# A change to a kernel

A Trainium2 kernel in raw Bass. Each change is traced through the code before it is run; then its result is given, and at the end why.

## The kernel

This version passes the check below. Parts that the changes do not touch are left out, as marked.

~~~python
from contextlib import ExitStack
import concourse.bass as bass
from concourse import mybir
ALU = mybir.AluOpType
ACT = mybir.ActivationFunctionType
F32 = mybir.dt.float32
I32 = mybir.dt.int32
U32 = mybir.dt.uint32
AX_X = mybir.AxisListType.X
P = 128
SLOTS = 8
STATIC = 4
CHUNK = 64
RING = 6
BIN = 63
SEARCH = 198
MASKED = -1.0e30
EPS = 1e-5
SLOPE = 0.2
class Steps:
    def __init__(self, eng, sem, base=0):
        self.eng, self.sem, self.base, self.n = eng, sem, base, 0
    def did(self, ins):
        ins.then_inc(self.sem, 1)
        self.n += 1
    def wait(self, back=0):
        if self.n - back > 0 or not isinstance(self.base, int):
            self.eng.wait_ge(self.sem, self.base + (self.n - back))
def bc(ap, axis, n):
    ap = ap.unsqueeze(axis)
    shape = list(ap.shape)
    shape[axis] = n
    return ap.to_broadcast(shape)
# ... lines 34 to 38 left out
    for _ in range(3):
# ... lines 40 to 47 left out
def shift_steps(nc, st, out, block, diff, half, bits, width):
    src, bufs = block, (half, block, out)
    for i, by in enumerate((4, 2, 1)):
        n = width + by - 1
        dst = bufs[i][:, :, 0:n]
        st.did(nc.vector.tensor_tensor(diff[:, :, 0:n], src[:, :, by:by + n], src[:, :, 0:n], ALU.subtract))
        st.wait()
        st.did(nc.vector.tensor_tensor(diff[:, :, 0:n], diff[:, :, 0:n], bc(bits[i], 2, n), ALU.mult))
        st.wait()
        st.did(nc.vector.tensor_tensor(dst, diff[:, :, 0:n], src[:, :, 0:n], ALU.add))
        st.wait()
        src = bufs[i]
def build(nc, x, src, dst, etype, conv, attn_l, attn_r, h_bias, gate_w, gate_b, W1, b1, W2, b2, out):
    N, D = x.shape
    E = src.shape[0]
    R, H, _, HD = conv.shape
    NE, _, HID = W1.shape
    KD, KH = D // P, HID // P
    HC = HD + 1
    AGG = H * HC
    ROW = AGG + H
    TN = 125
    T = N // TN
    J = N // TN
    EJ = E // TN
    W = -(-N // P)
    LAST = N - (W - 1) * P
    NF = E // SEARCH
    BW = CHUNK + SLOTS
    NB = E // SLOTS + 2
    NB += -NB % 16
    GN = NB * SLOTS + BW
    NBINS = BIN + 1
    assert TN * T == N and TN * EJ == E and EJ % SEARCH == 0 and D == H * HD and R * H == 32
    table = nc.dram_tensor("table", (N * R, ROW), F32).ap()
    node_tab = nc.dram_tensor("node_tab", (N, D + R * H), F32).ap()
    first_d = nc.dram_tensor("first_d", (NF,), F32).ap()
    edge_row = nc.dram_tensor("edge_row", (GN,), F32)
# ... lines 86 to 92 stand in the diff
    with ctx:
        def sb(name, shape, dt=F32, stack=ctx):
            return stack.enter_context(nc.sbuf_tensor(name, shape, dt))
        ident = sb("ident", [P, P])
# ... lines 97 to 103 stand in the diff
def phase1(nc, sb, sem, env):
    (x, src, dst, etype, conv, attn_l, attn_r, h_bias, table, node_tab, first_d, edge_row, blocks, start_d,
     ranked, nb_d, ident, idx_all, typ_all, rank_sb, nb_row, slot_id) = (env[k] for k in (
# ... lines 107 to 109 left out
    N, D, E, R, H, HD, KD, HC, AGG, ROW, TN, T, J, EJ, W, NF, BW, NB, GN, NBINS = (env[k] for k in (
        "N", "D", "E", "R", "H", "HD", "KD", "HC", "AGG", "ROW", "TN", "T", "J", "EJ", "W", "NF", "BW", "NB", "GN",
        "NBINS"))
    RH = R * H
    FEAT = R * D
    BANK = 512
# ... lines 116 to 121 left out
    with ctx:
        def t(name, shape, dt=F32):
            return sb(name, shape, dt, ctx)
# ... lines 125 to 159 left out
        hot = scratch[0:TN, 0:NBINS * J].rearrange("p (b j) -> p b j", b=NBINS)
        run = t("run", [TN, NBINS, J])
# ... lines 162 to 173 left out
        dchunk = wide[0:TN, 0:J * SEARCH].bitcast(I32).rearrange("p (j e) -> p j e", j=J)
        blk, half, diff = (wide[:, i * W * BW:(i + 1) * W * BW].rearrange("p (w k) -> p w k", w=W) for i in range(3))
        zero_f = t("zero_f", [1, GN - E])
# ... lines 177 to 183 stand in the diff
        off_ps = ctx.enter_context(nc.psum_tensor("off_ps", [P, BANK], F32))
        x_in = [sem(f"x_in{g}") for g in range(T // GT)]
# ... lines 186 to 195 left out
        blk_ok, blk_in, nb_ok, nb_out, nb_in = (sem(n) for n in ("blk_ok", "blk_in", "nb_ok", "nb_out", "nb_in"))
# ... lines 197 to 205 left out
        def _(sp):
# ... lines 207 to 223 left out
            sp.dma_start(flat_rows[0:E].rearrange("(p e) -> p e", **flat), erow[:]).then_inc(erow_out, 16)
            sp.dma_start(flat_rows[E:GN].rearrange("(p e) -> p e", p=1), zero_f[:]).then_inc(erow_out, 16)
            sp.wait_ge(erow_out, 32)
            sp.dma_start(blocks, bass.AP(edge_row, 0, [[SLOTS, NB], [1, BW]])).then_inc(blocks_out, 16)
# ... lines 228 to 232 left out
            sp.dma_start(ranked[N:W * P, :], zeros[0:PAD, :]).then_inc(zero_out, 16)
            sp.wait_ge(zero_out, 16)
            sp.wait_ge(ranked_out, 16 * J)
# ... lines 236 to 244 stand in the diff
                sp.wait_ge(xb_ok, g + 1)
                sp.dma_start(node_tab.rearrange("(t p) d -> p t d", p=TN)[:, g * GT:(g + 1) * GT, 0:D],
# ... lines 247 to 253 left out
        def _(pool):
# ... lines 255 to 257 left out
            g.memset(edges_end[:], float(E)).then_inc(pool_const, 1)
            g.memset(ident[:], 0.0).then_inc(ident0, 1)
# ... lines 260 to 267 left out
            g.iota(slot_i[:], pattern=[[1, CHUNK]], base=0, channel_multiplier=0).then_inc(pool_const, 1)
            pool.wait_ge(chunk_ok, 1)
            for j in range(J):
                g.indirect_dma_start(dchunk[:, j, :], None, dst.rearrange("(c e) -> c e", e=SEARCH),
                                     bass.IndirectOffsetOnAxis(chunk_u[:, j:j + 1], 0)).then_inc(chunk_in[j // 10], 16)
# ... lines 273 to 279 left out
            for w in range(W):
                g.indirect_dma_start(blk[:, w, :], None, blocks,
                                     bass.IndirectOffsetOnAxis(blk_u[:, w:w + 1], 0)).then_inc(blk_in, 16)
            pool.wait_ge(blk_in, 16 * W)
        @block.vector
        def _(dve):
            v = nc.vector
            st = Steps(dve, dstep)
            def go(ins):
                st.did(ins)
                st.wait()
            go(v.memset(ones[:], 1.0))
            for i in range(2):
                for h in range(H):
                    v.memset(stage[i][:, :, h * HC + HD:h * HC + HD + 1], 1.0).then_inc(ones_ok, 1)
# ... lines 295 to 297 left out
            v.scalar_tensor_tensor(out=erow[:], in0=src_sb[:], scalar=float(R), in1=typ_sb[:], op0=ALU.mult,
                                   op1=ALU.add).then_inc(erow_ok, 1)
# ... lines 300 to 320 left out
            dve.sem_inc(wa_ok, 1)
# ... lines 322 to 340 left out
            v.scalar_tensor_tensor(out=start[:], in0=cnt[:], scalar=float(SEARCH), in1=inner[:], op0=ALU.mult,
                                   op1=ALU.add).then_inc(start_ok, 1)
# ... lines 343 to 351 left out
            v.tensor_tensor(bin_cnt[:], run[:, :, J - 1], bin_st[:], ALU.subtract).then_inc(bins_ok, 1)
# ... lines 353 to 364 left out
            def residual(g):
                dve.wait_ge(xn_ok, (g + 1) * GT)
                s = slice(g * GT, (g + 1) * GT)
                v.tensor_tensor(x_all[:, s, :], x_all[:, s, :], bc(hb[:], 1, GT), ALU.add).then_inc(xb_ok, 1)
            residual(0)
            residual(1)
# ... lines 371 to 378 stand in the diff
            go(v.tensor_copy(deg_r[:], rank_sb[:, :, 2]))
            dve.wait_ge(blk_in, 16 * W)
            shift_steps(nc, st, typ_all[:], blk, diff, half, [bit_f[:, i, :] for i in range(3)], CHUNK)
# ... lines 382 to 390 left out
        def _(act):
# ... lines 392 to 396 left out
            def normalize(i, par):
                act.wait_ge(norm_ok, i // GT + 1)
                a.activation(xn[par][:], x_all[:, bass.ds(i, 1), :].rearrange("p o d -> p (o d)"), ACT.Identity,
                             bias=nmr[:, bass.ds(i, 1)], scale=rstd[:, bass.ds(i, 1)]).then_inc(xn_ok, 1)
# ... lines 401 to 405 left out
            def evacuate(i, par, pair, ahead):
# ... lines 407 to 410 left out
                for b in range(FB):
# ... lines 412 to 414 left out
                    a.copy(stage[par][:, b * RB:(b + 1) * RB, 0:AGG].rearrange("p r (h c) -> p r h c", h=H)[:, :, :, 0:HD],
                           feat_ps[b][0:TN, :].rearrange("p (r h d) -> p r h d", r=RB, h=H)).then_inc(feat_free[b], 1)
# ... lines 417 to 429 left out
            act.wait_ge(ones_ok, 2 * H)
# ... lines 431 to 438 left out
        def _(pe):
            m = nc.tensor
            def transposes(i, par):
# ... lines 442 to 444 left out
                for k in range(KD):
                    last = m.transpose(tr_ps[par][:, k * TN:(k + 1) * TN], xn[par][:, k * P:(k + 1) * P],
                                       ident[0:TN, 0:TN])
                last.then_inc(tr_ok, 1)
            def products(i, par, ahead=True):
                pe.wait_ge(xnT_ok, i + 1)
                for b in range(FB):
# ... lines 452 to 455 left out
                    for k in range(KD):
                        last = m.matmul(feat_ps[b][0:TN, :], xnT[par][:, k, :], wc[:, k, b * BANK:(b + 1) * BANK],
                                        start=(k == 0), stop=(k == KD - 1))
                    last.then_inc(feat_ok, 1)
# ... lines 460 to 462 left out
                for k in range(KD):
                    last = m.matmul(score_ps[0:TN, 0:2 * RH], xnT[par][:, k, :], wa[:, k, :], start=(k == 0),
                                    stop=(k == KD - 1))
                last.then_inc(score_ok, 1)
# ... lines 467 to 483 left out
def phase2(nc, sb, sem, env):
    (W1, b1, W2, b2, gate_w, gate_b, out, table, node_tab, blocks, ident, idx_all, typ_all, rank_sb, nb_row,
     slot_id) = (env[k] for k in (
         "W1", "b1", "W2", "b2", "gate_w", "gate_b", "out", "table", "node_tab", "blocks", "ident", "idx_all",
         "typ_all", "rank_sb", "nb_row", "slot_id"))
    N, D, E, R, H, HD, HC, AGG, ROW, W, LAST, BW, NE, HID, KD, KH = (env[k] for k in (
        "N", "D", "E", "R", "H", "HD", "HC", "AGG", "ROW", "W", "LAST", "BW", "NE", "HID", "KD", "KH"))
# ... lines 491 to 502 stand in the diff
    b2s = sb("b2s", [NE, D])
    gw = sb("gw", [P, KD, NE])
    gb = sb("gb", [P, NE])
    idx_st = [sb(f"idx_st{i}", [P, CHUNK + 1], U32) for i in range(2)]
    node_row = [sb(f"node_row{i}", [P, D + RH]) for i in range(2)]
    xo = [sb(f"xo{i}", [P, D]) for i in range(2)]
# ... lines 509 to 524 stand in the diff
    hn = sb("hn", [P, D])
# ... lines 526 to 532 left out
    hT = [sb(f"hT{i}", [P, KH, P]) for i in range(2)]
# ... lines 534 to 549 left out
    xbit_i = sb("xbit_i", [P, 3], I32)
# ... lines 551 to 557 stand in the diff
    xdeg = sb("xdeg", [P, 1])
    xmask = sb("xmask", [P, CHUNK])
    def bank(name):
        return env["ctx"].enter_context(nc.psum_tensor(name, [P, 512], F32))
    hid_ps = [bank(f"hid_ps{i}") for i in range(2)]
    y_ps = [bank(f"y_ps{i}") for i in range(2)]
    agg_ps, gate_ps, zt_ps = bank("agg_ps"), bank("gate_ps"), bank("zt_ps")
    b2_ps = zt_ps[:, 256:256 + D]
    cwt_ps = gate_ps[0:NE, 128:256]
# ... lines 567 to 589 stand in the diff
    def windows(eng, window):
# ... lines 591 to 595 left out
    def alone(eng, passed):
        eng.sem_inc(passed, 1)
# ... lines 598 to 615 stand in the diff
                return
            with eng.If(left > s):
# ... lines 618 to 626 left out
    def _(sp):
        w1_v = W1.rearrange("e (k p) n -> p e k n", p=P)
        w2_v = W2.rearrange("e (k p) n -> p e k n", p=P)
        for e in range(NE):
            sp.dma_start(w1[:, e], w1_v[:, e]).then_inc(w_in, 16)
            sp.dma_start(w2[:, e], w2_v[:, e]).then_inc(w_in2, 16)
        bt = Batches(sp, "sp")
        uses = [sp.alloc_register(f"uses{i}") for i in range(2)]
# ... lines 635 to 649 stand in the diff
    @block.gpsimd
    def _(pool):
        q = nc.gpsimd
        q.memset(er9[:], MASKED).then_inc(const_ok, 1)
# ... lines 654 to 671 stand in the diff
            q.indirect_dma_start(node_row[par][:], None, node_tab,
# ... lines 673 to 689 stand in the diff
                pool.wait_ge(xblk_ok, n)
                alone(pool, pool_passed)
                q.indirect_dma_start(xraw[:, 0, :], None, blocks,
                                     bass.IndirectOffsetOnAxis(xblk[:], 0)).then_inc(xblk_in, 16)
# ... lines 694 to 701 left out
        for i in range(2):
            pool.wait_ge(out_done[i], 16 * (W // 2))
    @block.vector
    def _(dve):
        v = nc.vector
        bt = Batches(dve, "dve")
        chunks = dve.alloc_register("dve_chunks")
        dve.reg_mov(chunks, 0)
        def stage(w, par):
            v.tensor_copy(idx_st[par][:, 0:CHUNK], idx_all[:, bass.ds(w, 1), :].rearrange("p o k -> p (o k)")
                          ).then_inc(stage_step, 1)
            dve.wait_ge(stage_step, w + 1)
            v.tensor_copy(idx_st[par][:, CHUNK:CHUNK + 1],
                          rank_sb[:, bass.ds(w, 1), 0]).then_inc(idx_staged, 1)
        def begin(w, par, half):
            st = Steps(dve, begin_step, w * N_BEGIN)
# ... lines 718 to 777 stand in the diff
            st.did(v.tensor_tensor(hn[:].rearrange("p (h d) -> p h d", h=H), acc[:, :, 0:HD], bc(r4[:], 2, HD),
                                   ALU.mult))
            st.wait()
            after(dve, out_done[par], half * 16)
            st.did(v.tensor_tensor(xo[par][:], hn[:], node_row[par][:, 0:D], ALU.add))
            st.wait()
            st.did(v.bn_stats(st6[:], xo[par][:]))
            st.wait()
            alone(dve, dve_passed)
            st.did(v.bn_aggr(mv2[:], st6[:]))
            st.wait()
            st.did(v.tensor_scalar(varp[:], mv2[:, 1:2], EPS, None, ALU.add))
            st.wait()
            rsqrt_steps(nc, st, rstd2[:], varp[:], tmp1[:])
            assert st.n == N_POST, st.n
            v.tensor_scalar(z[:], xo[par][:], mv2[:, 0:1], rstd2[:, 0:1], ALU.subtract, ALU.mult).then_inc(z_ok, 1)
        def gate_in_steps(u):
            st = Steps(dve, gate_step, u * N_GATE)
            dve.wait_ge(logit_ok, u + 1)
            st.did(v.tensor_tensor(lg[:], gate_ps[:, 0:NE], gb[:], ALU.add))
            st.wait()
            alone(dve, dve_passed)
            st.did(v.max(mx8[:], lg[:]))
            st.wait()
            v.tensor_scalar(nm[:], mx8[:, 0:1], -0.5, None, ALU.mult).then_inc(gate_in, 1)
            alone(dve, dve_passed)
            st.did(v.max_index(ix8[:], mx8[:], lg[:]))
            st.wait()
            st.did(v.tensor_copy(ixf[:], ix8[:, 0:2]))
            return st
        def gate_out_steps(u, st):
            dve.wait_ge(gden_ok, u + 1)
            st.did(v.reciprocal(gp[:], gden[:]))
            st.wait()
            st.did(v.tensor_scalar(gp[:], gp[:], 2.0, -1.0, ALU.mult, ALU.add))
            st.wait()
            st.did(v.tensor_reduce(gsum[:], gp[:], AX_X, ALU.add))
            st.wait()
            st.did(v.reciprocal(gsum[:], gsum[:]))
            st.did(v.tensor_scalar(gmask[:], slot_id[:, 0:NE], ixf[:, 0:1], None, ALU.is_equal))
            st.wait()
            st.did(v.scalar_tensor_tensor(out=gmask[:], in0=slot_id[:, 0:NE], scalar=ixf[:, 1:2], in1=gmask[:],
                                          op0=ALU.is_equal, op1=ALU.add))
            st.wait()
            st.did(v.tensor_scalar(gp[:], gp[:], gsum[:, 0:1], None, ALU.mult))
            st.wait()
            assert st.n == N_GATE, st.n
            v.tensor_tensor(cw[:], gp[:], gmask[:], ALU.mult).then_inc(cw_ok, 1)
        def mix_start(u, par):
            st = Steps(dve, mix_step, u * N_MIX)
            dve.wait_ge(cw_ok, u + 1)
            dve.wait_ge(z_ok, u + 1)
            dve.wait_ge(b2_ok, u + 1)
            st.did(v.tensor_tensor(xo[par][:], xo[par][:], b2_ps, ALU.add))
            return st
        def mix(u, par, p, st):
            dve.wait_ge(w2_ok, u * NE + 2 * p + 2)
            for e in (2 * p, 2 * p + 1):
                st.wait()
                st.did(v.scalar_tensor_tensor(out=xo[par][:], in0=y_ps[p % 2][:, (e % 2) * D:(e % 2 + 1) * D],
                                              scalar=cw[:, e:e + 1], in1=xo[par][:], op0=ALU.mult, op1=ALU.add))
            st.wait()
            dve.sem_inc(y_used, 1)
        def finish(u, par, st):
            assert st.n == N_MIX
            v.tensor_copy(oid[par][:], rank_sb[:, bass.ds(u, 1), 0]).then_inc(out_ok, 1)
        def further_chunk(w):
# ... lines 845 to 847 left out
            def go(ins):
                st.did(ins)
                st.wait()
# ... lines 851 to 855 left out
            dve.sem_inc(xblk_ok, 1)
            for i, by in enumerate((4, 2, 1)):
                go(v.tensor_scalar(xbit_i[:, i:i + 1], xst_i[:], by, None, ALU.bitwise_and))
            go(v.tensor_copy(xbit[:, :, 0], xbit_i[:]))
# ... lines 860 to 866 stand in the diff
            go(v.tensor_scalar(xmask[:], slot_id[:], xdeg[:, 0:1], None, ALU.is_ge))
            go(v.scalar_tensor_tensor(out=typ_cur[:], in0=xmask[:], scalar=float(R), in1=xlow[:], op0=ALU.mult,
                                      op1=ALU.add))
            go(v.tensor_scalar(typ_cur[:], typ_cur[:], float(R), None, ALU.min))
# ... lines 871 to 907 stand in the diff
                          par)
# ... lines 909 to 916 stand in the diff
        u = W - 1
        gate_out_steps(u, gate_in_steps(u))
        st = mix_start(u, 1)
# ... lines 920 to 923 left out
    def _(act):
# ... lines 925 to 927 left out
        act.dma_start(b2s[:], b2).then_inc(const_in, 16)
# ... lines 929 to 939 stand in the diff
        def gate_den(u):
            act.wait_ge(gate_in, u + 1)
# ... lines 942 to 987 stand in the diff
        t = nc.tensor
        bt = Batches(pe, "pe")
        def z_turn(u):
            pe.wait_ge(z_ok, u + 1)
            for k in range(KD):
                last = t.transpose(zt_ps[:, k * P:(k + 1) * P], z[:, k * P:(k + 1) * P], ident[:])
            last.then_inc(ztr_ok, 1)
            pe.wait_ge(zT_ok, u + 1)
# ... lines 996 to 1002 stand in the diff
                    for k in range(KD):
# ... lines 1004 to 1009 stand in the diff
                for k in range(KH):
                    last = t.matmul(y_ps[p % 2][:, (e % 2) * D:(e % 2 + 1) * D], hT[e % 2][:, k, :], w2[:, e, k, :],
                                    start=(k == 0), stop=(k == KH - 1))
                last.then_inc(w2_ok, 1)
        def cw_turn(u):
            pe.wait_ge(cw_ok, u + 1)
            t.transpose(cwt_ps, cw[:], ident[:]).then_inc(cwt_ok, 1)
# ... lines 1017 to 1047 stand in the diff
        pe.wait_ge(w_in2, 16 * NE)
        windows(pe, window)
# ... lines 1050 to 1060 stand in the diff
    import numpy as _np
    import concourse.bacc as _bacc
# ... lines 1063 to 1074 left out
~~~

## The check

Each version is built for the chip and then run in the instruction-level simulator with its race detector on. The run must end, and the outputs must be finite and agree with the reference within bounds. A version can fail by a data race, a semaphore race, a deadlock, NaN or inf, wrong values, a read of memory that it has not written, or a refusal by the build. The simulator fills memory that was never written with NaN and refuses most reads of bytes that still belong to an earlier tile.

## Change 1, to the kernel above

~~~diff
--- before.py
+++ after.py
@@ -86,7 +86,7 @@
     blocks = nc.dram_tensor("blocks", (NB, BW), F32).ap()
     start_d = nc.dram_tensor("start_d", (N + 1,), F32).ap()
     ranked = nc.dram_tensor("ranked", (W * P, 4), I32).ap()
-    nb_d = nc.dram_tensor("nb_d", (W,), I32).ap()
+    nb_d = nc.dram_tensor("nb_d", (W, 2), I32).ap()
     ctx = ExitStack()
     def sem(name):
         return ctx.enter_context(nc.semaphore(name))
@@ -97,7 +97,7 @@
         idx_all = sb("idx_all", [P, W, CHUNK], U32)
         typ_all = sb("typ_all", [P, W, CHUNK])
         rank_sb = sb("rank_sb", [P, W, 4], I32)
-        nb_row = sb("nb_row", [1, W], I32)
+        nb_row = sb("nb_row", [1, 2 * W], I32)
         slot_id = sb("slot_id", [P, CHUNK])
         phase1(nc, sb, sem, locals())
         phase2(nc, sb, sem, locals())
@@ -177,7 +177,7 @@
         deg_r = t("deg_r", [P, W])
         rank_w = t("rank_w", [W, P, 4], I32)
         mx = t("mx", [W, 1])
-        nb_i = t("nb_i", [W, 1], I32)
+        nb_i = t("nb_i", [W, 2], I32)
         feat_ps = [ctx.enter_context(nc.psum_tensor(f"feat_ps{b}", [P, BANK], F32)) for b in range(FB)]
         score_ps = ctx.enter_context(nc.psum_tensor("score_ps", [P, BANK], F32))
         tr_ps = [ctx.enter_context(nc.psum_tensor(f"tr_ps{i}", [P, BANK], F32)) for i in range(2)]
@@ -236,9 +236,9 @@
             sp.dma_start(rank_sb[:], ranked.rearrange("(w p) c -> p w c", p=P)).then_inc(rank_in, 16)
             sp.dma_start(rank_w[:], ranked.rearrange("(w p) c -> w p c", p=P)).then_inc(rank_in, 16)
             sp.wait_ge(nb_ok, 1)
-            sp.dma_start(nb_d.rearrange("(w o) -> w o", o=1), nb_i[:]).then_inc(nb_out, 16)
+            sp.dma_start(nb_d, nb_i[:]).then_inc(nb_out, 16)
             sp.wait_ge(nb_out, 16)
-            sp.dma_start(nb_row[:], nb_d.rearrange("(o w) -> o w", o=1)).then_inc(nb_in, 16)
+            sp.dma_start(nb_row[:], nb_d.rearrange("(o w) c -> o (w c)", o=1)).then_inc(nb_in, 16)
             sp.wait_ge(nb_in, 16)
             sp.wait_ge(blocks_out, 16)
             for g in range(T // GT):
@@ -371,8 +371,9 @@
             dve.wait_ge(rank_in, 32)
             v.tensor_scalar(blk_u[:].bitcast(I32), rank_sb[:, :, 1], 3, None, ALU.logical_shift_right).then_inc(blk_ok, 1)
             go(v.tensor_reduce(mx[:], rank_w[:, :, 2], AX_X, ALU.max))
-            go(v.tensor_scalar(nb_i[:], mx[:], float(SLOTS - 1 - SLOTS * STATIC), 0.0, ALU.add, ALU.max))
-            v.tensor_scalar(nb_i[:], nb_i[:], 3, None, ALU.logical_shift_right).then_inc(nb_ok, 1)
+            go(v.tensor_copy(nb_i[:, 1:2], mx[:]))
+            go(v.tensor_scalar(nb_i[:, 0:1], mx[:], float(SLOTS - 1 - SLOTS * STATIC), 0.0, ALU.add, ALU.max))
+            v.tensor_scalar(nb_i[:, 0:1], nb_i[:, 0:1], 3, None, ALU.logical_shift_right).then_inc(nb_ok, 1)
             for i, by in enumerate((4, 2, 1)):
                 go(v.tensor_scalar(bit_i[:, i, :], rank_sb[:, :, 1], by, None, ALU.bitwise_and))
                 go(v.tensor_scalar(bit_f[:, i, :], bit_i[:, i, :], 1.0 / by, None, ALU.mult))
@@ -491,12 +492,15 @@
     RH = R * H
     R1 = R + 1
     HALF = SLOTS // 2
+    NS = STATIC * SLOTS
     S1 = SLOTS + 1
     PAIRS = NE // 2
     assert PAIRS == STATIC and W % 2 == 0
-    N_FRONT, N_EX, N_ACC, N_BEGIN, N_POST, N_GATE, N_MIX, N_CHUNK = 7, 2, 2, 5, 22, 11, 1 + NE, 25
-    rows = sb("rows", [P, RING, SLOTS, ROW])
-    prod = sb("prod", [P, SLOTS, AGG])
+    N_FRONT, N_EX, N_BEGIN, N_POST, N_GATE, N_MIX = 7, 6, 4, 21, 11, 1 + NE
+    N_XFRONT, N_XEX, N_XACC, N_CHUNK = 7, 4, 1, 25
+    rows = [sb(f"rows{i}", [P, NS, ROW]) for i in range(2)]
+    xrows = sb("xrows", [P, 2, SLOTS, ROW])
+    xprod = sb("xprod", [P, HALF, AGG])
     w1 = sb("w1", [P, NE, KD, HID])
     w2 = sb("w2", [P, NE, KH, D])
     b1t = sb("b1t", [P, NE, KH])
@@ -509,16 +513,13 @@
     oid = [sb(f"oid{i}", [P, 1], U32) for i in range(2)]
     typ_cur = sb("typ_cur", [P, CHUNK])
     er9 = sb("er9", [P, H, R1])
-    hot9 = sb("hot9", [P, SLOTS, R1])
-    er_hot = sb("er_hot", [P, SLOTS, H, R1])
-    score = sb("score", [P, SLOTS, H])
-    ebuf = sb("ebuf", [P, H, S1])
+    hot9 = sb("hot9", [P, NS, R1])
+    er_hot = sb("er_hot", [P, NS, H, R1])
+    score = sb("score", [P, NS, H])
+    ebuf, diff, th, den, rden, ex = (sb(n, [P, H, NS]) for n in ("ebuf", "e_diff", "th", "den", "rden", "ex"))
+    xebuf, xdiff, xth, xden, xrden, xex = (sb(n, [P, H, S1]) for n in ("xebuf", "xdiff", "xth", "xden", "xrden",
+                                                                       "xex"))
     m_new = sb("m_new", [P, H])
-    diff = sb("e_diff", [P, H, S1])
-    th = sb("th", [P, H, S1])
-    den = sb("den", [P, H, S1])
-    rden = sb("rden", [P, H, S1])
-    ex = sb("ex", [P, H, S1])
     acc = sb("acc", [P, H, HC])
     r4 = sb("r4", [P, H])
     valid = sb("valid", [P, 1])
@@ -551,7 +552,7 @@
     xbit = sb("xbit", [P, 3, 1])
     xraw = sb("xraw", [P, 1, BW])
     xhalf = sb("xhalf", [P, 1, BW])
-    xdiff = sb("xdiff", [P, 1, BW])
+    xby = sb("xby", [P, 1, BW])
     xidx_f = sb("xidx_f", [P, 1, CHUNK])
     xidx = sb("xidx", [P, CHUNK], U32)
     xlow = sb("xlow", [P, CHUNK], I32)
@@ -567,23 +568,29 @@
     w_in, w_in2, const_in = sem("w_in"), sem("w_in2"), sem("const_in")
     const_ok = sem("const_ok")
     idx_staged = sem("idx_staged")
-    row_landed = [sem(f"row_landed{i}") for i in range(RING)]
-    rows_ready = sem("rows_ready")
+    row_landed = [[sem(f"row_landed{i}_{k}") for k in range(STATIC)] for i in range(2)]
+    xrow_landed = [sem(f"xrow_landed{i}") for i in range(2)]
+    xrows_ready = sem("xrows_ready")
+    cleared = sem("cleared")
     node_landed = [sem(f"node_landed{i}") for i in range(2)]
     diff_ok, th_ok, den_ok = sem("diff_ok"), sem("th_ok"), sem("den_ok")
-    weighted = sem("weighted")
+    xdiff_ok, xth_ok, xden_ok = sem("xdiff_ok"), sem("xth_ok"), sem("xden_ok")
     folded = sem("folded")
     agg_ok = sem("agg_ok")
+    acc_ok = sem("acc_ok")
+    xfolded, xagg_ok = sem("xfolded"), sem("xagg_ok")
     z_ok, ztr_ok, zT_ok = sem("z_ok"), sem("ztr_ok"), sem("zT_ok")
     logit_ok, gate_in, gth_ok, gden_ok, cw_ok, cwt_ok, cwT_ok, b2_ok = (sem(n) for n in (
         "logit_ok", "gate_in", "gth_ok", "gden_ok", "cw_ok", "cwt_ok", "cwT_ok", "b2_ok"))
     hid_ok, gelu_ok, w2_ok, y_used = sem("hid_ok"), sem("gelu_ok"), sem("w2_ok"), sem("y_used")
     out_ok, out_done = sem("out_ok"), [sem(f"out_done{i}") for i in range(2)]
     pool_passed, dve_passed = sem("pool_passed"), sem("dve_passed")
+    clear_step = sem("clear_step")
     xblk_ok, xblk_in, xidx_ok = sem("xblk_ok"), sem("xblk_in"), sem("xidx_ok")
-    (front_step, ex_step, acc_step, begin_step, post_step, gate_step, mix_step, chunk_step, stage_step) = (
-        sem(n) for n in ("front_step", "ex_step", "acc_step", "begin_step", "post_step", "gate_step", "mix_step",
+    (front_step, ex_step, begin_step, post_step, gate_step, mix_step, chunk_step, stage_step) = (
+        sem(n) for n in ("front_step", "ex_step", "begin_step", "post_step", "gate_step", "mix_step",
                          "chunk_step", "stage_step"))
+    xfront_step, xex_step, xacc_step = sem("xfront_step"), sem("xex_step"), sem("xacc_step")
     def after(eng, s, value):
         if not isinstance(value, int) or value > 0:
             eng.wait_ge(s, value)
@@ -598,18 +605,13 @@
     class Batches:
         def __init__(self, eng, name):
             self.eng = eng
-            self.total, self.before = eng.alloc_register(f"{name}_total"), eng.alloc_register(f"{name}_before")
+            self.total = eng.alloc_register(f"{name}_total")
             eng.reg_mov(self.total, 0)
-            eng.reg_mov(self.before, 0)
         def enter(self, w):
-            nb = self.eng.value_load(nb_row[0:1, bass.ds(w, 1)], min_val=0, max_val=E // SLOTS + 1 - STATIC) + STATIC
-            if isinstance(w, int) and w == 0:
-                return nb, 0, 0
-            g = self.eng.snap(self.total, min_val=STATIC)
-            return nb, g, (0 if isinstance(w, int) and w == 1 else self.eng.snap(self.before, min_val=STATIC))
+            more = self.eng.value_load(nb_row[0:1, bass.ds(w * 2, 1)], min_val=0, max_val=E // SLOTS + 1 - STATIC)
+            return more + STATIC, (0 if isinstance(w, int) and w == 0 else self.eng.snap(self.total, min_val=0))
         def leave(self, w, nb, g):
-            self.eng.reg_mov(self.before, g)
-            self.eng.reg_mov(self.total, nb + g)
+            self.eng.reg_mov(self.total, (nb - STATIC) + g)
     def further_batches(eng, nb, batch, chunk):
         def chain(s, c, left):
             if s == SLOTS:
@@ -635,15 +637,12 @@
         for r in uses:
             sp.reg_mov(r, 0)
         def window(w, par, half):
-            nb, g, _ = bt.enter(w)
-            for s in range(STATIC):
-                sp.wait_ge(row_landed[s], (w + 1) * (16 * SLOTS))
-                sp.sem_inc(rows_ready, 1)
+            nb, g = bt.enter(w)
             def batch(s, i, c):
                 u = uses[s % 2]
                 sp.reg_add(u, u, 16 * SLOTS)
-                sp.wait_ge(row_landed[STATIC + s % 2], sp.snap(u, min_val=16 * SLOTS))
-                sp.sem_inc(rows_ready, 1)
+                sp.wait_ge(xrow_landed[s % 2], sp.snap(u, min_val=16 * SLOTS))
+                sp.sem_inc(xrows_ready, 1)
             further_batches(sp, nb, batch, lambda c: None)
             bt.leave(w, nb, g)
         windows(sp, window)
@@ -654,18 +653,24 @@
         bt = Batches(pool, "pool")
         chunks = pool.alloc_register("pool_chunks")
         pool.reg_mov(chunks, 0)
-        def gather(buf, idx, col):
-            for k in range(SLOTS):
-                q.indirect_dma_start(rows[:, buf, k, :], None, table,
+        def gather(buf, landed, idx, col, slots):
+            for k in slots:
+                q.indirect_dma_start(buf[:, k, :], None, table,
                                      bass.IndirectOffsetOnAxis(idx[:, col + k:col + k + 1], 0)
-                                     ).then_inc(row_landed[buf], 16)
+                                     ).then_inc(landed, 16)
+        def gather_if(needed, spared, buf, landed, idx, col, slots):
+            with pool.If(needed):
+                gather(buf, landed, idx, col, slots)
+            with pool.If(spared):
+                pool.sem_inc(landed, 16 * len(slots))
         def scatter(v, par, n=P):
             pool.wait_ge(out_ok, v + 1)
             alone(pool, pool_passed)
             q.indirect_dma_start(out, bass.IndirectOffsetOnAxis(oid[par][0:n, :], 0), xo[par][0:n, :],
                                  None).then_inc(out_done[par], 16)
         def window(w, par, half):
-            nb, g, before = bt.enter(w)
+            nb, g = bt.enter(w)
+            degree = pool.value_load(nb_row[0:1, bass.ds(w * 2 + 1, 1)], min_val=0, max_val=E)
             pool.wait_ge(idx_staged, w + 1)
             after(pool, z_ok, w - 1)
             alone(pool, pool_passed)
@@ -673,17 +678,27 @@
                                  bass.IndirectOffsetOnAxis(idx_st[par][:, CHUNK:CHUNK + 1], 0)
                                  ).then_inc(node_landed[par], 16)
             for s in range(STATIC):
-                if not isinstance(w, int) or w > 0:
-                    pool.wait_ge(weighted, before + s + 1)
+                if s % 2 == 0 and (not isinstance(w, int) or w >= 2):
+                    pool.wait_ge(agg_ok, (w - 2) * 2 + (1 + s // 2))
                     alone(pool, pool_passed)
-                gather(s, idx_st[par], s * SLOTS)
+                if isinstance(w, int) and s == STATIC - 1:
+                    pool.wait_ge(cleared, 1)
+                lo = s * SLOTS
+                buf, landed = rows[par][:, lo:lo + SLOTS, :], row_landed[par][s]
+                if s < STATIC - 1:
+                    gather(buf, landed, idx_st[par], lo, range(SLOTS))
+                else:
+                    gather(buf, landed, idx_st[par], lo, range(HALF))
+                    gather_if(degree > lo + HALF, lo + HALF + 1 > degree, buf, landed, idx_st[par], lo,
+                              range(HALF, SLOTS))
             def batch(s, i, c):
-                if isinstance(c, int) and s < STATIC + 2:
-                    after(pool, weighted, g)
-                else:
-                    pool.wait_ge(weighted, i + (g - 1))
+                pool.wait_ge(xfolded, i + g - (STATIC - 1) if not isinstance(i, int) else g + (i - STATIC + 1))
                 alone(pool, pool_passed)
-                gather(STATIC + s % 2, idx_st[par] if isinstance(c, int) else xidx, s * SLOTS)
+                idx = idx_st[par] if isinstance(c, int) else xidx
+                buf, landed, lo = xrows[:, s % 2], xrow_landed[s % 2], s * SLOTS
+                gather(buf, landed, idx, lo, range(HALF))
+                last = i * SLOTS + HALF
+                gather_if(degree > last, last + 1 > degree, buf, landed, idx, lo, range(HALF, SLOTS))
             def chunk(c):
                 pool.reg_add(chunks, chunks, 1)
                 n = pool.snap(chunks, min_val=1)
@@ -718,60 +733,92 @@
             dve.wait_ge(node_landed[par], (half + 1) * 16)
             st.did(v.tensor_copy(er9[:, :, 0:R].rearrange("p h r -> p r h"),
                                  node_row[par][:, D:D + RH].rearrange("p (r h) -> p r h", r=R)))
-            st.did(v.memset(ebuf[:, :, SLOTS:S1], MASKED))
-            st.did(v.memset(acc[:], 0.0))
             st.did(v.memset(coff[:], 0.0))
             st.did(v.tensor_copy(typ_cur[:], typ_all[:, bass.ds(w, 1), :].rearrange("p o k -> p (o k)")))
+            st.did(v.tensor_scalar(valid[:], rank_sb[:, bass.ds(w, 1), 2], 0.0, None, ALU.is_gt))
             st.wait()
             assert st.n == N_BEGIN
-        def front(g, buf, col):
-            st = Steps(dve, front_step, g * N_FRONT)
-            after(dve, front_step, g * N_FRONT)
-            st.did(v.tensor_tensor(hot9[:], bc(typ_cur[:, col], 2, R1),
-                                   bc(slot_id[:, 0:R1], 1, SLOTS), ALU.is_equal))
-            st.wait()
-            st.did(v.tensor_tensor(er_hot[:], bc(er9[:], 1, SLOTS), bc(hot9[:], 2, H), ALU.mult))
-            st.wait()
-            st.did(v.tensor_reduce(score[:], er_hot[:], AX_X, ALU.add))
-            st.wait()
-            dve.wait_ge(rows_ready, g + 1)
-            st.did(v.tensor_tensor(score[:], score[:], rows[:, buf, :, AGG:ROW], ALU.add))
-            st.wait()
-            st.did(v.scalar_tensor_tensor(out=ebuf[:, :, 0:SLOTS].rearrange("p h k -> p k h"), in0=score[:],
-                                          scalar=SLOPE, in1=score[:], op0=ALU.mult, op1=ALU.max))
-            st.wait()
+        def scores(st, n, col, el, landed, out_e):
+            hot, eh, sc = hot9[:, 0:n], er_hot[:, 0:n], score[:, 0:n]
+            st.did(v.tensor_tensor(hot, bc(typ_cur[:, col], 2, R1), bc(slot_id[:, 0:R1], 1, n), ALU.is_equal))
+            st.wait()
+            st.did(v.tensor_tensor(eh, bc(er9[:], 1, n), bc(hot, 2, H), ALU.mult))
+            st.wait()
+            st.did(v.tensor_reduce(sc, eh, AX_X, ALU.add))
+            st.wait()
+            landed()
+            st.did(v.tensor_tensor(sc, sc, el, ALU.add))
+            st.wait()
+            st.did(v.scalar_tensor_tensor(out=out_e.rearrange("p h k -> p k h"), in0=sc, scalar=SLOPE, in1=sc,
+                                          op0=ALU.mult, op1=ALU.max))
+            st.wait()
+        def front(w, par, half):
+            st = Steps(dve, front_step, w * N_FRONT)
+            def landed():
+                for s in range(STATIC):
+                    dve.wait_ge(row_landed[par][s], (half + 1) * (16 * SLOTS))
+            scores(st, NS, slice(0, NS), rows[par][:, :, AGG:ROW], landed, ebuf[:])
             st.did(v.tensor_reduce(m_new[:], ebuf[:], AX_X, ALU.max))
             st.wait()
-            v.tensor_tensor(diff[:], ebuf[:], bc(m_new[:], 2, S1), ALU.subtract).then_inc(diff_ok, 1)
-            dve.wait_ge(diff_ok, g + 1)
-            st.did(v.tensor_copy(ebuf[:, :, SLOTS], m_new[:]))
+            v.tensor_tensor(diff[:], ebuf[:], bc(m_new[:], 2, NS), ALU.subtract).then_inc(diff_ok, 1)
+            st.did(v.tensor_copy(xebuf[:, :, SLOTS], m_new[:]))
+            st.wait()
+            dve.wait_ge(diff_ok, w + 1)
             assert st.n == N_FRONT
-        def weigh(g, buf):
-            st = Steps(dve, ex_step, g * N_EX)
-            dve.wait_ge(den_ok, g + 1)
+        def exps(w):
+            st = Steps(dve, ex_step, w * N_EX)
+            dve.wait_ge(den_ok, w + 1)
             st.did(v.reciprocal(rden[:], den[:]))
             st.wait()
             st.did(v.tensor_scalar(ex[:], rden[:], 2.0, -1.0, ALU.mult, ALU.add))
             st.wait()
-            after(dve, agg_ok, g)
-            v.tensor_tensor(prod[:].rearrange("p k (h c) -> p k h c", h=H),
-                            rows[:, buf, :, 0:AGG].rearrange("p k (h c) -> p k h c", h=H),
-                            bc(ex[:, :, 0:SLOTS].rearrange("p h k -> p k h"), 3, HC), ALU.mult).then_inc(weighted, 1)
-            dve.wait_ge(weighted, g + 1)
-            v.tensor_tensor(prod[:, 0:HALF], prod[:, 0:HALF], prod[:, HALF:SLOTS], ALU.add).then_inc(folded, 1)
-        def accumulate(g):
-            st = Steps(dve, acc_step, g * N_ACC)
-            after(dve, acc_step, g * N_ACC)
-            st.did(v.tensor_tensor(acc[:], acc[:], bc(ex[:, :, SLOTS], 2, HC), ALU.mult))
-            st.wait()
-            dve.wait_ge(agg_ok, g + 1)
-            st.did(v.tensor_tensor(acc[:], acc[:], agg_ps[:, 0:AGG].rearrange("p (h c) -> p h c", h=H), ALU.add))
-            assert st.n == N_ACC
-        def post(w, par, half, g_end):
+            return st
+        def weigh(w, par, s, st):
+            lo = s * SLOTS
+            r = rows[par][:, lo:lo + SLOTS, 0:AGG].rearrange("p k (h c) -> p k h c", h=H)
+            st.did(v.tensor_tensor(r, r, bc(ex[:, :, lo:lo + SLOTS].rearrange("p h k -> p k h"), 3, HC), ALU.mult))
+            if s % 2:
+                st.wait()
+                a, b = (rows[par][:, i:i + SLOTS, 0:AGG] for i in (lo - SLOTS, lo))
+                v.tensor_tensor(a, a, b, ALU.add).then_inc(folded, 1)
+            if s == STATIC - 1:
+                assert st.n == N_EX
+        def take(w):
+            dve.wait_ge(agg_ok, w * 2 + 2)
+            v.tensor_copy(acc[:], agg_ps[:, 0:AGG].rearrange("p (h c) -> p h c", h=H)).then_inc(acc_ok, 1)
+            dve.wait_ge(acc_ok, w + 1)
+        def further(j, buf, col):
+            st = Steps(dve, xfront_step, j * N_XFRONT + 1)
+            st.wait()
+            scores(st, SLOTS, col, xrows[:, buf, :, AGG:ROW], lambda: dve.wait_ge(xrows_ready, j + 1),
+                   xebuf[:, :, 0:SLOTS])
+            st.did(v.tensor_reduce(m_new[:], xebuf[:], AX_X, ALU.max))
+            st.wait()
+            v.tensor_tensor(xdiff[:], xebuf[:], bc(m_new[:], 2, S1), ALU.subtract).then_inc(xdiff_ok, 1)
+            dve.wait_ge(xdiff_ok, j + 1)
+            st.did(v.tensor_copy(xebuf[:, :, SLOTS], m_new[:]))
+            assert st.n == N_XFRONT
+            st = Steps(dve, xex_step, j * N_XEX + 1)
+            dve.wait_ge(xden_ok, j + 1)
+            st.did(v.reciprocal(xrden[:], xden[:]))
+            st.wait()
+            st.did(v.tensor_scalar(xex[:], xrden[:], 2.0, -1.0, ALU.mult, ALU.add))
+            st.wait()
+            r = xrows[:, buf, :, 0:AGG].rearrange("p k (h c) -> p k h c", h=H)
+            st.did(v.tensor_tensor(r, r, bc(xex[:, :, 0:SLOTS].rearrange("p h k -> p k h"), 3, HC), ALU.mult))
+            st.wait()
+            v.tensor_tensor(xprod[:], xrows[:, buf, 0:HALF, 0:AGG], xrows[:, buf, HALF:SLOTS, 0:AGG], ALU.add
+                            ).then_inc(xfolded, 1)
+            st.did(v.tensor_tensor(acc[:], acc[:], bc(xex[:, :, SLOTS], 2, HC), ALU.mult))
+            st.wait()
+            assert st.n == N_XEX
+            dve.wait_ge(xagg_ok, j + 1)
+            v.tensor_tensor(acc[:], acc[:], agg_ps[:, 0:AGG].rearrange("p (h c) -> p h c", h=H), ALU.add
+                            ).then_inc(xacc_step, N_XACC)
+            dve.wait_ge(xacc_step, j + 2)
+        def post(w, par, half):
             st = Steps(dve, post_step, w * N_POST)
-            dve.wait_ge(acc_step, g_end * N_ACC)
             st.did(v.reciprocal(r4[:], acc[:, :, HD]))
-            st.did(v.tensor_scalar(valid[:], rank_sb[:, bass.ds(w, 1), 2], 0.0, None, ALU.is_gt))
             st.wait()
             st.did(v.tensor_scalar(r4[:], r4[:], valid[:, 0:1], None, ALU.mult))
             st.wait()
@@ -860,7 +907,7 @@
             for i, by in enumerate((4, 2)):
                 go(v.tensor_scalar(xbit[:, i, :], xbit[:, i, :], 1.0 / by, None, ALU.mult))
             dve.wait_ge(xblk_in, n * 16 + 16)
-            shift_steps(nc, st, xidx_f[:], xraw[:], xdiff[:], xhalf[:], [xbit[:, i, :] for i in range(3)], CHUNK)
+            shift_steps(nc, st, xidx_f[:], xraw[:], xby[:], xhalf[:], [xbit[:, i, :] for i in range(3)], CHUNK)
             go(v.tensor_copy(xidx[:], xidx_f[:, 0, :]))
             go(v.tensor_scalar(xlow[:], xidx[:].bitcast(I32), R - 1, None, ALU.bitwise_and))
             go(v.tensor_tensor(xdeg[:], rank_sb[:, one, 2], coff[:], ALU.subtract))
@@ -871,37 +918,36 @@
             assert st.n == N_CHUNK, st.n
             dve.sem_inc(xidx_ok, 1)
         def window(w, par, half):
-            nb, g, _ = bt.enter(w)
+            nb, g = bt.enter(w)
             u, upar = w - 1, 1 - par
             ffn = not isinstance(w, int) or w > 0
             begin(w, par, half)
-            for s in range(STATIC):
-                front(g + s, s, slice(s * SLOTS, (s + 1) * SLOTS))
-                if ffn and s == 0:
-                    gate = gate_in_steps(u)
-                if ffn and s == 1:
-                    st = mix_start(u, upar)
-                if ffn and s >= 1:
-                    mix(u, upar, s - 1, st)
-                if s:
-                    accumulate(g + (s - 1))
-                weigh(g + s, s)
-                if ffn and s == 0:
-                    gate_out_steps(u, gate)
+            front(w, par, half)
+            if ffn:
+                gate = gate_in_steps(u)
+            st = exps(w)
+            if ffn:
+                gate_out_steps(u, gate)
+            weigh(w, par, 0, st)
+            weigh(w, par, 1, st)
+            if ffn:
+                xo_st = mix_start(u, upar)
+                mix(u, upar, 0, xo_st)
+            weigh(w, par, 2, st)
+            weigh(w, par, 3, st)
+            if ffn:
+                mix(u, upar, 1, xo_st)
+                mix(u, upar, 2, xo_st)
+            take(w)
             with dve.If(nb > STATIC):
-                with dve.Fori(STATIC - 1, nb - 1) as last:
-                    i = dve.snap(last + 1, min_val=STATIC)
+                with dve.Fori(STATIC, nb) as i:
                     with dve.If(6 < (SLOTS - 1) - (i & (SLOTS - 1))):
                         further_chunk(w)
-                    buf = STATIC + (i & 1)
-                    front(g + i, buf, bass.ds((i & (SLOTS - 1)) * SLOTS, SLOTS))
-                    accumulate(g + last)
-                    weigh(g + i, buf)
-            accumulate(g + nb - 1)
-            post(w, par, half, g + nb)
+                    further(i - STATIC + g, i & 1, bass.ds((i & (SLOTS - 1)) * SLOTS, SLOTS))
+            post(w, par, half)
             if ffn:
-                mix(u, upar, PAIRS - 1, st)
-                finish(u, upar, st)
+                mix(u, upar, PAIRS - 1, xo_st)
+                finish(u, upar, xo_st)
             if not isinstance(w, int):
                 with dve.If(w < W - 2):
                     stage(nc.s_assert_within(w + 2, 2, W - 1, skip_runtime_bounds_check_because="the If bounds it"),
@@ -909,8 +955,16 @@
             else:
                 stage(w + 2, par)
             bt.leave(w, nb, g)
+        for s in (xfront_step, xex_step, xacc_step):
+            dve.sem_inc(s, 1)
+        dve.sem_inc(xfolded, 2)
         stage(0, 0)
         stage(1, 1)
+        v.memset(rows[0][:, NS - HALF:NS, :], 0.0).then_inc(clear_step, 1)
+        v.memset(rows[1][:, NS - HALF:NS, :], 0.0).then_inc(clear_step, 1)
+        v.memset(xrows[:, :, HALF:SLOTS, :], 0.0).then_inc(clear_step, 1)
+        dve.wait_ge(clear_step, 3)
+        dve.sem_inc(cleared, 1)
         dve.wait_ge(const_ok, 1)
         dve.wait_ge(const_in, 64)
         windows(dve, window)
@@ -929,11 +983,11 @@
         act.dma_start(b1t[:], b1.rearrange("e (m p) -> p e m", p=P), allow_slow_non_contiguous=True).then_inc(const_in, 16)
         act.wait_ge(const_in, 64)
         bt = Batches(act, "act")
-        def den_of(g):
-            act.wait_ge(diff_ok, g + 1)
-            a.activation(th[:], diff[:], ACT.Tanh, scale=0.5).then_inc(th_ok, 1)
-            act.wait_ge(th_ok, g + 1)
-            a.activation(den[:], th[:], ACT.Copy, bias=1.0, scale=-1.0).then_inc(den_ok, 1)
+        def den_of(n, d, d_ok, t, t_ok, out, out_ok):
+            act.wait_ge(d_ok, n + 1)
+            a.activation(t[:], d[:], ACT.Tanh, scale=0.5).then_inc(t_ok, 1)
+            act.wait_ge(t_ok, n + 1)
+            a.activation(out[:], t[:], ACT.Copy, bias=1.0, scale=-1.0).then_inc(out_ok, 1)
         def z_in(u):
             act.wait_ge(ztr_ok, u + 1)
             a.copy(zT[:], zt_ps[:, 0:D].rearrange("p (k n) -> p k n", k=KD)).then_inc(zT_ok, 1)
@@ -942,46 +996,45 @@
             a.activation(gth[:], lg[:], ACT.Tanh, bias=nm[:, 0:1], scale=0.5).then_inc(gth_ok, 1)
             act.wait_ge(gth_ok, u + 1)
             a.activation(gden[:], gth[:], ACT.Copy, bias=1.0, scale=-1.0).then_inc(gden_ok, 1)
-        def gelus(u, p):
-            for e in (2 * p, 2 * p + 1):
-                act.wait_ge(hid_ok, u * NE + e + 1)
-                after(act, w2_ok, u * NE + e - 1)
-                for m in range(KH):
-                    last = a.activation(hT[e % 2][:, m, :], hid_ps[e % 2][:, m * P:(m + 1) * P], ACT.Gelu,
-                                        bias=b1t[:, e, m:m + 1])
-                    if m < KH - 1:
-                        last.then_inc(gelu_ok, 1)
-                last.then_inc(gelu_ok, 1)
+        def gelu(u, e):
+            act.wait_ge(hid_ok, u * NE + e + 1)
+            after(act, w2_ok, u * NE + e - 1)
+            for m in range(KH):
+                a.activation(hT[e % 2][:, m, :], hid_ps[e % 2][:, m * P:(m + 1) * P], ACT.Gelu,
+                             bias=b1t[:, e, m:m + 1]).then_inc(gelu_ok, 1)
         def cwt_in(u):
             act.wait_ge(cwt_ok, u + 1)
             a.copy(cwT[:], cwt_ps).then_inc(cwT_ok, 1)
         def window(w, par, half):
-            nb, g, _ = bt.enter(w)
+            nb, g = bt.enter(w)
             ffn = not isinstance(w, int) or w > 0
             u = w - 1
             if ffn:
                 z_in(u)
-            for s in range(STATIC):
-                den_of(g + s)
-                if ffn and s == 0:
-                    gate_den(u)
-                if ffn and s < PAIRS - 1:
-                    gelus(u, s)
-                if ffn and s == 0:
-                    cwt_in(u)
+                gelu(u, 0)
+            den_of(w, diff, diff_ok, th, th_ok, den, den_ok)
+            if ffn:
+                gate_den(u)
+                for e in range(1, 4):
+                    gelu(u, e)
+                cwt_in(u)
+                for e in range(4, NE - 2):
+                    gelu(u, e)
             with act.If(nb > STATIC):
                 with act.Fori(STATIC, nb) as i:
-                    den_of(g + i)
+                    den_of(i - STATIC + g, xdiff, xdiff_ok, xth, xth_ok, xden, xden_ok)
             if ffn:
-                gelus(u, PAIRS - 1)
+                for e in range(NE - 2, NE):
+                    gelu(u, e)
             bt.leave(w, nb, g)
         windows(act, window)
         u = W - 1
         z_in(u)
+        gelu(u, 0)
         gate_den(u)
-        for p in range(PAIRS):
-            gelus(u, p)
-            if p == 0:
+        for e in range(1, NE):
+            gelu(u, e)
+            if e == 3:
                 cwt_in(u)
     @block.tensor
     def _(pe):
@@ -996,7 +1049,7 @@
             for k in range(KD):
                 last = t.matmul(gate_ps[:, 0:NE], zT[:, k, :], gw[:, k, :], start=(k == 0), stop=(k == KD - 1))
             last.then_inc(logit_ok, 1)
-        def experts(u, p):
+        def hidden(u, p):
             for e in (2 * p, 2 * p + 1):
                 after(pe, gelu_ok, (u * NE + e - 1) * KH)
                 for m in range(KH):
@@ -1004,6 +1057,7 @@
                         last = t.matmul(hid_ps[e % 2][:, m * P:(m + 1) * P], w1[:, e, k, m * P:(m + 1) * P],
                                         zT[:, k, :], start=(k == 0), stop=(k == KD - 1))
                 last.then_inc(hid_ok, 1)
+        def second(u, p):
             after(pe, y_used, u * PAIRS + p - 1)
             for e in (2 * p, 2 * p + 1):
                 pe.wait_ge(gelu_ok, (u * NE + e + 1) * KH)
@@ -1017,31 +1071,42 @@
         def b2_term(u):
             pe.wait_ge(cwT_ok, u + 1)
             t.matmul(b2_ps, cwT[:], b2s[:], start=True, stop=True).then_inc(b2_ok, 1)
-        def sums(g):
-            pe.wait_ge(folded, g + 1)
-            after(pe, acc_step, g * N_ACC)
+        def sums(w, par, half):
+            pe.wait_ge(folded, w * 2 + (half + 1))
+            for k in range(SLOTS):
+                last = t.matmul(agg_ps[:, 0:AGG], ident[:], rows[par][:, 2 * half * SLOTS + k, 0:AGG],
+                                start=(half == 0 and k == 0), stop=(half == 1 and k == SLOTS - 1))
+            last.then_inc(agg_ok, 1)
+        def further_sums(j, w):
+            pe.wait_ge(xfolded, j + 3)
+            pe.wait_ge(acc_ok, w + 1)
+            pe.wait_ge(xacc_step, j + 1)
             for k in range(HALF):
-                last = t.matmul(agg_ps[:, 0:AGG], ident[:], prod[:, k, :], start=(k == 0), stop=(k == HALF - 1))
-            last.then_inc(agg_ok, 1)
+                last = t.matmul(agg_ps[:, 0:AGG], ident[:], xprod[:, k, :], start=(k == 0), stop=(k == HALF - 1))
+            last.then_inc(xagg_ok, 1)
         def window(w, par, half):
-            nb, g, _ = bt.enter(w)
+            nb, g = bt.enter(w)
             ffn = not isinstance(w, int) or w > 0
             u = w - 1
             if ffn:
                 z_turn(u)
-            for s in range(STATIC):
-                if ffn and s == 1:
-                    b2_term(u)
-                if ffn and s < PAIRS - 1:
-                    experts(u, s)
-                if ffn and s == 0:
-                    cw_turn(u)
-                sums(g + s)
+                hidden(u, 0)
+                second(u, 0)
+                hidden(u, 1)
+                cw_turn(u)
+                second(u, 1)
+                b2_term(u)
+            sums(w, par, 0)
+            if ffn:
+                hidden(u, 2)
+                second(u, 2)
+            sums(w, par, 1)
             with pe.If(nb > STATIC):
                 with pe.Fori(STATIC, nb) as i:
-                    sums(g + i)
+                    further_sums(i - STATIC + g, w)
             if ffn:
-                experts(u, PAIRS - 1)
+                hidden(u, 3)
+                second(u, 3)
             bt.leave(w, nb, g)
         pe.wait_ge(const_in, 64)
         pe.wait_ge(w_in, 16 * NE)
@@ -1050,11 +1115,12 @@
         u = W - 1
         z_turn(u)
         for p in range(PAIRS):
+            hidden(u, p)
+            if p == 1:
+                cw_turn(u)
+            second(u, p)
             if p == 1:
                 b2_term(u)
-            experts(u, p)
-            if p == 0:
-                cw_turn(u)
 _INS = ['x', 'src', 'dst', 'edge_type_8', 'L0_gnn_conv_weights', 'L0_gnn_attn_l', 'L0_gnn_attn_r', 'L0_gnn_h_bias',
         'L0_ffn_gate_w', 'L0_ffn_gate_b', 'L0_ffn_W1', 'L0_ffn_b1', 'L0_ffn_W2', 'L0_ffn_b2']
 def kernel(**inputs):
~~~

### Trace

1. The diff in order.
- `nb_d`, `nb_row`, `nb_i` grow to two ints per window: further batches, and maximum degree.
- The SP DMAs for them change shape, and a `tensor_copy` fills column 1.
- The step constants change. `rows` becomes two buffers of 32 slots, with `xrows`, `xprod` and an x-set of softmax buffers for further batches. `prod` goes.
- Semaphores: `row_landed[2][4]`, `xrow_landed`, `xrows_ready`, `cleared`, `xfolded`, `xagg_ok`, `acc_ok` and step counters are new. `weighted` and `acc_step` go.
- `Batches` now counts further batches only.
- Pool gathers per parity and may spare half a batch. DVE handles 32 slots at once and folds in place. ACT and PE are reordered.

2. Metadata. `go(v.tensor_copy(nb_i[:, 1:2], mx[:]))` completes before the last op raises `nb_ok`. The store is [W,2] to [W,2]; the load flattens to [1,2W]. Reads at `w * 2` and `w * 2 + 1` match.

3. Constants.
- `begin`: er9, coff, typ_cur, valid = 4.
- `front`: five in `scores`, reduce, copy = 7.
- `exps` 2 plus four `weigh` = 6.
- `further`: 7, then reciprocal, scalar, multiply, acc multiply = 4.
- `post` loses `valid`: 22 to 21. All agree.

4. Are rows landed before DVE reads them? `row_landed[par][s]` must reach `(half + 1) * 128`. For s=0..2 eight gathers give 128. For s=3 four give 64, and either four more or `pool.sem_inc(landed, 64)` adds the rest. The conditions `degree > 28` and `29 > degree` are complements. The immediate 64 cannot replace a DMA share, since the full sum is needed. Window 2 gathers into `rows[0]` only after `agg_ok` of window 0, which follows DVE's wait, so counts of two windows do not mix.

5. What do spared slots 28..31 hold? `v.memset(rows[0][:, NS - HALF:NS, :], 0.0)` and its twin precede `cleared`; Pool waits on it at w=0 and 1 before s=3. Later they hold finite stale rows scaled by ex at most 1. Such slots have type R, so er9 gives -1e30 and ex becomes 2·0.5-1=0. With degree 0 all ex are 1, the sum is finite and `valid` zeroes it. `xrows` halves are cleared too.

6. Reuse of `rows[par]`. At w=2, s=0 Pool waits `agg_ok >= 1`, s=2 waits 2; at w=10, 17 and 18. `agg_ok` half 0 follows `folded` 2w+1, after slots 0..15 were read by DVE and 0..7 by PE. The second half covers 16..31. The score columns were read earlier by DVE.

7. In-place weighing. The multiplies for s=0 and s=1 are disjoint; `st.wait()` precedes the fold `a + b` into `a`. PE reads `2 * half * SLOTS + k`, slots 0..7 and 16..23. The Trainium skill warns that the drain does not make same-engine read-after-write safe; the wait supplies it.

8. `agg_ps`. Half 0 opens with start, half 1 adds; no other group uses this bank. `take` waits 2w+2. The next `sums(w+1, ...)` needs `folded`, issued by DVE after `acc_ok` and any `xacc_step` wait. `further_sums` waits `acc_ok >= w+1` and `xacc_step >= j+1`, with one preset. The bank is never shared in time.

9. Further batches. Pre-increments are 1 for three counters and 2 for `xfolded`. Batch j=0: steps wait base 1; PE waits `xfolded >= 3`; DVE waits `xagg_ok >= 1`, then `xacc_step >= 2`. Batch j=5 waits 36, 8, 6, 7. `xprod` is rewritten only after `xagg_ok` of the prior batch.

10. Is `xrows[:, s % 2]` free when refilled? Pool waits `xfolded >= g + i - 3`, with preset 2, so folds through j-2 are done. Inside a window the buffer alternates, so this is exact. Across windows, i restarts at 4, buffer 0. If window w had one further batch, its j-1 used buffer 0 too, and the next window's batch at i=4 waits only for j-2. The old line waited for all `g`. The printed `z_ok >= w-1` and `agg_ok` waits reach only window w-2. The scatter lines that might add order are left out. The gap needs two consecutive windows with further batches, the first with an odd number. Windows come from a `ranked` table, and the spared half at degree 28 suggests that few windows pass 32 edges; if only window 0 has a further batch, nothing collides. The printed lines do not settle the data.

11. Does the reordered chain deadlock? PE: z_turn, hidden 0; ACT: z_in, gelu 0, den (needs only DVE front), gate_den, gelu 1. DVE: gate_in needs logits, exps needs den, gate_out needs gden. PE second 0, hidden 1 (gelu 0 and 1 done), cw_turn after cw. ACT gelu 2, 3 need `w2_ok` 1, 2; then cwt_in. PE second 1 needs `y_used` u·4, then b2. `sums` half 0 follows weigh 0,1, which precede mix_start. Second 2 needs mix 0, issued first. Mix 2 follows weigh 3 and waits for second 2. Hidden 3 needs five gelus, second 3 needs mix 1. Every wait is met.

12. Shared banks. `cwt_ps` is written after `cw_ok`, hence after DVE read the logits; PE's later logits follow `cwT_ok`. `b2_ps` is read by DVE before the `z_ok` that lets PE transpose again. `zT` is rewritten only after in-order PE transposes.

13. Index buffers. `stage(w + 2)` runs after DVE waited for all gathers that read `idx_st[par]`. `xdiff` is renamed `xby` at its one printed old use.

14. Space: `rows` plus `xrows` go from 48 to 80 row slots, and `prod` halves. W and HID are not printed, so the total cannot be formed.

15. Forecast: the main path closes everywhere. The riskiest new access is the first `xrows` gather of a window, closed by `xfolded` only when the previous window's batches were even or absent. With degree-ordered windows and rare batches past 32, a pass is likelier, with the race on `xrows` the chief alternative and space next.

Verdict before the run: it passes the check (chance of passing: 64 in 100).

### Result

The version failed with a data race.

~~~text
RaceCondition: Single-core race (core 0)
WRITE(xrows) without proper synchronization with prior op WRITE(xrows) that updates xrow_landed0 to 144, but this WRITE only waited on xrow_landed0 >= 128. Both are SDMA packets (numbered per (queue, engine) ring, over the whole run, in the order their producers registered them): prior is packets on SWDGE queue 0 (qPoolDynamic) engines 0,1,2,3,4,5,6,7,8,9,10,11,12,13,14,15 (#139 on engine 0); current is packets on SWDGE queue 0 (qPoolDynamic) engines 0,1,2,3,4,5,6,7,8,9,10,11,12,13,14,15 (#180 on engine 0): same ring (engine 0), but no packet from #139 up to (not including) #180 carries DMB or [cut]
Prior Instruction I-2098 :  PL DMACopy out=[dt.float32@xrows_set:[[4224, 128], [1, 264]]] in=[dt.float32@table_set:[[264, 30000], [1, 264]], dt.uint32@idx_st0_set+48:[[65, 128], [1, 1]], R[Pool_last_index_2096]] queue=qPoolDynamic mode=Copy oob_is_err=True cce_op=AluOpType.bypass single_packet=False ant_dge_precooked=False  update:S[xrow_landed0]+=16
Current Instruction I-2724 :  PL DMACopy out=[dt.float32@xrows_set:[[4224, 128], [1, 264]]] in=[dt.float32@table_set:[[264, 30000], [1, 264]], dt.uint32@idx_st1_set+32:[[65, 128], [1, 1]], R[Pool_last_index_2722]] queue=qPoolDynamic mode=Copy oob_is_err=True cce_op=AluOpType.bypass single_packet=False ant_dge_precooked=False  update:S[xrow_landed0]+=16
Prior Instruction Traceback:
  File
~~~

## Trying a fix

Step 10 found it. The 144 belongs to the prior write, column 48 of `idx_st0` (batch 6); the current write, column 32 of `idx_st1` (batch 4), had waited for only 128. Window 0 evidently left an odd three batches; the first batch needs every earlier fold, `g + 2`.

~~~diff
--- before.py
+++ after.py
@@ -693,5 +693,5 @@
                               range(HALF, SLOTS))
             def batch(s, i, c):
-                pool.wait_ge(xfolded, i + g - (STATIC - 1) if not isinstance(i, int) else g + (i - STATIC + 1))
+                pool.wait_ge(xfolded, i + g - (STATIC - 1) if not isinstance(i, int) else g + max(i - STATIC + 1, 2))
                 alone(pool, pool_passed)
                 idx = idx_st[par] if isinstance(c, int) else xidx
~~~

With the preset of 2, `xfolded >= g + 2` means that all g earlier folds are done, so both `xrows` buffers are free at i=4. From i=5 on the value is unchanged. Window 0 waits for the preset alone, and later windows wait only for folds whose gathers Pool issued before, so no cycle appears. Space already held. A second fault in later windows, hidden so far, remains the main risk. Chance of passing: 83 in 100.

The patched version stopped with an error in the simulator.

~~~text
RuntimeError: Attempt to update semaphore #169 xrow_landed1 but it's being used by a software dma
~~~

### A second try, on top of the first

The `xrows` race is no longer reported; a fault behind it now shows. The simulator refuses an engine's update of `xrow_landed1` because a software DMA uses that semaphore. Pool's gathers raise it by 16 each, and in the spared branch `gather_if` has Pool raise it by 64 with `pool.sem_inc(landed, 16 * len(slots))`. Step 4 checked only the sum. The Trainium skill's DMA page asks for a semaphore dedicated to DMA. The static call of `gather_if` makes the same slip on `row_landed[par][3]`. A repair that keeps the sparing can let the waiter know the count: SP reads the degree, adds 64 or 128 to a register per buffer, waits for exactly that, then raises `xrows_ready`, or a new `rows_ready` for DVE.

~~~diff
--- before.py
+++ after.py
@@ -571,5 +571,5 @@
     row_landed = [[sem(f"row_landed{i}_{k}") for k in range(STATIC)] for i in range(2)]
     xrow_landed = [sem(f"xrow_landed{i}") for i in range(2)]
-    xrows_ready = sem("xrows_ready")
+    rows_ready, xrows_ready = sem("rows_ready"), sem("xrows_ready")
     cleared = sem("cleared")
     node_landed = [sem(f"node_landed{i}") for i in range(2)]
@@ -634,13 +634,19 @@
             sp.dma_start(w2[:, e], w2_v[:, e]).then_inc(w_in2, 16)
         bt = Batches(sp, "sp")
-        uses = [sp.alloc_register(f"uses{i}") for i in range(2)]
+        uses = [sp.alloc_register(f"uses{i}") for i in range(4)]
         for r in uses:
             sp.reg_mov(r, 0)
         def window(w, par, half):
             nb, g = bt.enter(w)
+            degree = sp.value_load(nb_row[0:1, bass.ds(w * 2 + 1, 1)], min_val=0, max_val=E)
+            def await_rows(landed, u, last):
+                sp.reg_add(u, u, 16 * HALF)
+                with sp.If(degree > last):
+                    sp.reg_add(u, u, 16 * HALF)
+                sp.wait_ge(landed, sp.snap(u, min_val=16 * HALF))
+            await_rows(row_landed[par][STATIC - 1], uses[2 + par], NS - HALF)
+            sp.sem_inc(rows_ready, 1)
             def batch(s, i, c):
-                u = uses[s % 2]
-                sp.reg_add(u, u, 16 * SLOTS)
-                sp.wait_ge(xrow_landed[s % 2], sp.snap(u, min_val=16 * SLOTS))
+                await_rows(xrow_landed[s % 2], uses[s % 2], i * SLOTS + HALF)
                 sp.sem_inc(xrows_ready, 1)
             further_batches(sp, nb, batch, lambda c: None)
@@ -659,9 +665,7 @@
                                      bass.IndirectOffsetOnAxis(idx[:, col + k:col + k + 1], 0)
                                      ).then_inc(landed, 16)
-        def gather_if(needed, spared, buf, landed, idx, col, slots):
+        def gather_if(needed, buf, landed, idx, col, slots):
             with pool.If(needed):
                 gather(buf, landed, idx, col, slots)
-            with pool.If(spared):
-                pool.sem_inc(landed, 16 * len(slots))
         def scatter(v, par, n=P):
             pool.wait_ge(out_ok, v + 1)
@@ -690,6 +694,5 @@
                 else:
                     gather(buf, landed, idx_st[par], lo, range(HALF))
-                    gather_if(degree > lo + HALF, lo + HALF + 1 > degree, buf, landed, idx_st[par], lo,
-                              range(HALF, SLOTS))
+                    gather_if(degree > lo + HALF, buf, landed, idx_st[par], lo, range(HALF, SLOTS))
             def batch(s, i, c):
                 pool.wait_ge(xfolded, i + g - (STATIC - 1) if not isinstance(i, int) else g + max(i - STATIC + 1, 2))
@@ -699,5 +702,5 @@
                 gather(buf, landed, idx, lo, range(HALF))
                 last = i * SLOTS + HALF
-                gather_if(degree > last, last + 1 > degree, buf, landed, idx, lo, range(HALF, SLOTS))
+                gather_if(degree > last, buf, landed, idx, lo, range(HALF, SLOTS))
             def chunk(c):
                 pool.reg_add(chunks, chunks, 1)
@@ -756,6 +759,7 @@
             st = Steps(dve, front_step, w * N_FRONT)
             def landed():
-                for s in range(STATIC):
+                for s in range(STATIC - 1):
                     dve.wait_ge(row_landed[par][s], (half + 1) * (16 * SLOTS))
+                dve.wait_ge(rows_ready, w + 1)
             scores(st, NS, slice(0, NS), rows[par][:, :, AGG:ROW], landed, ebuf[:])
             st.did(v.tensor_reduce(m_new[:], ebuf[:], AX_X, ALU.max))
~~~

Only gathers now raise the landing semaphores. SP and Pool test the same degree against 28 or `i * SLOTS + HALF`, so the register equals the increments issued. SP waits in Pool's gather order, so no cycle appears, and a refill still follows DVE's use of the old rows. New risks are three registers on SP, one more semaphore and the register add under `sp.If`. Spared halves now run for the first time, so a fault in the stale slots could still show. Chance of passing: 77 in 100.

The patched version passed the check.

The run passes with both patches together; none was run on a chip. The rounded-up wait cures the `xrows` fault, and the SP count removes Pool's increments. After an even number of batches, the first wait of a window is stricter than buffer 0 needs, and that overlap is given up; the sparing stays. How `further_batches` hands `i` to `batch` is among the lines left out; both patches rest on its being the batch number, and a plain int in the first chunk of a window.

## Why change 1 failed

A later DMA's write is not ordered after an earlier DMA's write, even on one ring; here it takes a wait that follows the earlier DMA's completion, as the message and the Trainium skill's DMA page bear out. Before the change `after(pool, weighted, g)` covered every batch of the earlier windows; the new `xfolded` line, with its preset of 2, left the last of them out at i=4.

The second rule comes from the simulator's refusal, with the same page's advice to dedicate a semaphore to DMA: an engine does not raise a semaphore that a software DMA is using. Before the change `row_landed` was raised by gathers alone, eight for each batch.

A chip can be harmed by the first fault, depending on timing: rows may be replaced before DVE reads them (not run). Whether the second harms one is not shown.

The trace in hindsight. Step 10 found the first fault, then discounted it by assuming that "few windows pass 32 edges" and that perhaps only window 0 has a further batch. Nothing printed supports that. The threshold at 28 comes from `lo + HALF` with lo=24 and says nothing about the degrees. The kernel carries `Fori(STATIC, nb)`, a chain to `SLOTS` and `further_chunk` for more than 64 edges, so further batches could not be ruled out. Step 15 repeats the guess as a preference for a pass.

Step 4's full count of 128 holds, but it did not ask whether Pool may raise a semaphore that its own gathers are using. The second run refused exactly that, and the patched version counts on SP instead.

Step 8's "no other group uses this bank" is too wide: `further_sums` opens groups in `agg_ps` too. The same step goes on to order them, so its finding stands.

Step 11 says that hidden 3 needs five gelus. That holds for e=6; e=7 needs six, which ACT issues before its loop, so its finding stands.

To carry over. When a change replaces a wait for all earlier batches by a sliding count, test the first batches of a window after a number of batches that is not a multiple of the buffer count, wherever the buffer index restarts but the count does not. A gap found there should not be discounted by a guess about the input. Where a transfer is spared, also ask who may raise its semaphore: the waiter can count the transfers issued, so that no engine has to make up the missing ones on a semaphore that a software DMA is using.
